# A change to a kernel

A Trainium2 kernel in raw Bass. Each change is traced through the code before it is run; then its result is given, and at the end why.

## The inputs

The reference program's inputs, by name, type and shape:

~~~text
x: float32 [16, 56, 128]
ctx_1024: float32 [16, 1500, 128]
mask_Bx1xSxS2_if1: int32 [16, 1, 56, 1500]
g_xattn: float32 [2]
g_ffn: float32 [2]
L0_xattn_Wv: float32 [8, 8]
L0_xattn_Wk: float32 [8, 8]
L0_xattn_Wq: float32 [8, 8]
L0_xattn_Wo: float32 [128, 128]
L0_xattn_bo: float32 [128]
L0_ffn_gate_w: float32 [128, 8]
L0_ffn_sh_gate: float32 [128, 256]
L0_ffn_sh_up: float32 [128, 256]
L0_ffn_sh_down: float32 [256, 128]
L0_ffn_rt_gate: float32 [8, 128, 256]
L0_ffn_rt_up: float32 [8, 128, 256]
L0_ffn_rt_down: float32 [8, 256, 128]
L1_xattn_Wq: float32 [1024, 128]
L1_xattn_bq: float32 [1024]
L1_xattn_Wkv: float32 [2048, 128]
L1_xattn_bkv: float32 [2048]
L1_xattn_Wo: float32 [128, 1024]
L1_xattn_bo: float32 [128]
L1_ffn_w_gate: float32 [512, 128]
L1_ffn_w_up: float32 [512, 128]
L1_ffn_w_down: float32 [128, 512]
~~~

## The kernel

This version passes the check below. Parts that the changes do not touch are left out, as marked.

~~~python
import concourse.bass as bass
from concourse import mybir
from contextlib import ExitStack
import math
import struct
F32 = mybir.dt.float32
F16 = mybir.dt.float16
BF16 = mybir.dt.bfloat16
I32 = mybir.dt.int32
ALU = mybir.AluOpType
ACT = mybir.ActivationFunctionType
AX = mybir.AxisListType
def wait(engine, semaphore, value):
    if not isinstance(value, int) or value > 0:
        engine.wait_ge(semaphore, value)
def flamingo_kernel(nc, x, ctx_in, mask, g_xattn, g_ffn,
                    wv0, wk0, wq0, wo0, bo0, gate_w, sh_gate, sh_up, sh_down, rt_gate, rt_up, rt_down,
                    wq1, bq1, wkv1, bkv1, wo1, bo1, w_gate, w_up, w_down, out):
    B, S, E = x.shape
    S2 = ctx_in.shape[1]
    H = 16
# ... lines 22 to 25 left out
    ROWS = H * S
    NTOK = B * S
    TT = NTOK // 128
    HALF = NTOK // 2
# ... lines 30 to 41 left out
    NE = gate_w.shape[1]
    INNER0 = sh_gate.shape[1]
    IC = INNER0 // 128
    INNER1 = w_gate.shape[0]
    JC = INNER1 // 128
# ... lines 47 to 51 left out
    W_SCALE = 2.0 ** 8
    ROUND = 1.5 * 2.0 ** 23
    LAST = B // 2 - 1
    EARLY = (B - 2) * S // 128
    ctx = ExitStack()
    with ctx:
# ... lines 58 to 60 left out
        def sem(name):
            if name not in sems:
                sems[name] = ctx.enter_context(nc.semaphore(name))
            return sems[name]
        ident = sb("ident", [128, 128])
# ... lines 66 to 75 left out
        expert_row = sb("expert_row", [NE, NE, 128], F16)
        x_tok = sb("x_tok", [128, TT, E])
        x_norm = sb("x_norm", [128, TT, E])
        x_norm_t = sb("x_norm_t", [128, NTOK])
# ... lines 80 to 82 left out
        block_t = sb("block_t", [128, NTOK])
        gates = sb("gates", [128, 4])
        tanh_g = sb("tanh_g", [128, 4])
# ... lines 86 to 92 left out
        logits = sb("logits", [128, TT, NE])
# ... lines 94 to 96 left out
        one_hot = sb("one_hot", [128, TT, NE])
        one_hot_t = sb("one_hot_t", [NE, NTOK], F16)
# ... lines 99 to 107 left out
        ident_b = sb("ident_b", [128, 128], BF16)
# ... lines 109 to 124 left out
        at = [0]
        def carve(shape, dt=F32):
            size = 1
            for n in shape[1:]:
                size *= n
            words = size if dt in (F32, I32) else (size + 1) // 2
            t = region[0:shape[0], at[0]:at[0] + words]
            at[0] += words
            assert at[0] <= REGION, at[0]
            if dt is not F32:
                t = t.bitcast(dt)
            if len(shape) > 2:
                dims = [f"d{n}" for n in range(len(shape) - 1)]
                t = t.rearrange(f"p ({' '.join(dims)}) -> p {' '.join(dims)}", **dict(zip(dims, shape[1:])))
            return t
# ... lines 140 to 153 left out
        at[0] = split_at
# ... lines 155 to 165 left out
        at[0] = before_p0
# ... lines 167 to 173 left out
        at[0] = 0
# ... lines 175 to 181 left out
        g_split = carve([128, NE + 1, 2, INNER0], F16)
        u_split = carve([128, NE + 1, 2, INNER0], F16)
        scores_dead = at[0]
        d_split = carve([128, NE + 1, 2, IC, 128], F16)
        at[0] = 0
        q1 = carve([128, 2, B, ROWS], F16)
# ... lines 188 to 196 left out
        before_p1 = at[0]
        p1 = [carve([128, 2, KC, 128 * (b - a)], F16) for a, b in GROUPS1]
        u1 = carve([128, 2, ROWS])
        at[0] = before_p1
        a1_w = carve([128, H, 128])
        xs_split = carve([128, 2, NTOK], F16)
        xn_split = carve([128, 2, NTOK], F16)
        x_exp = [carve([128, 2, 512], F16) for _ in range(2)]
# ... lines 205 to 211 stand in the diff
        tern_words = words // 2
        halves1 = [t.bitcast(F16).rearrange("p (n c k) -> p n c k", n=2, c=KC)
                   for t in (u_flat[:, tern_words:tern_words + KC * 128], wg_sb[:].rearrange("p n j h -> p (n j h)"))]
        w_tern, w_tern_t = (t.bitcast(BF16).rearrange("p (n j h) -> p n j h", n=3, j=JC)
                            for t in (g_flat[:, words:words + words // 2], u_flat[:, 0:words // 2]))
        at[0] = 0
        xq = carve([128, TT, E], BF16)
# ... lines 219 to 227 left out
        bank = ctx.enter_context(nc.psum_tensor("bank", [128, 8, 512], F32))
        U_BANK = 7
        T_BANK = 6
        def score_banks1(par, t):
            first = 3 * ((t + par) % 2)
# ... lines 233 to 276 left out
        def wait_apart(engine, name, *waits):
            for semaphore, count in waits:
                wait(engine, semaphore, count)
            engine.sem_inc(sem(f"passed_{name}"), 1)
# ... lines 281 to 288 left out
        def per_use(b, par, n):
            if isinstance(b, int):
                return ((b - par) // 2 + 1) * n
# ... lines 292 to 299 stand in the diff
            return bank[:, T_BANK, 128 * (t % 4):128 * (t % 4 + 1)]
        def late_turned(t):
            return bank[:, 7, 128:256]
        LATE_AT = 3
        assert EARLY == TT - 1
        def in_bank_7(t):
# ... lines 306 to 336 left out
        def sync_keep(sp, b, par, third):
            if third == 0:
                wait_apart(sp, "sp", (sem("pv_done1"), 4 * (b - 1)))
            part = slice(4 * third, 4 * third + 4)
# ... lines 341 to 343 left out
        def sync_turn1(sp, b, par, t):
            grp = 0 if t < GROUPS1[1][0] else 1
            first = GROUPS1[grp][0]
# ... lines 347 to 365 left out
        def _(sp):
# ... lines 367 to 423 left out
            sp.wait_ge(sem("w_tern"), 3)
# ... lines 425 to 450 left out
        def pool_rstd(pool, number, tiles_before, tiles):
            a, z = tiles
            pool.wait_ge(sem("ln_var"), tiles_before + z - a)
            pool.tensor_scalar(rstd[:, a:z], mean_var[:, a:z, 1], EPS, None, ALU.add).then_inc(sem("ln_eps"), 1)
            pool.wait_ge(sem("ln_eps"), number + 1)
            pool.tensor_tensor(rstd[:, a:z], rstd[:, a:z], half_neg[:, a:z], ALU.pow).then_inc(sem("ln_rstd"), 1)
# ... lines 457 to 461 left out
        def _(pool):
# ... lines 463 to 537 left out
            def layer0(b, par, first, last):
# ... lines 539 to 550 left out
                if isinstance(b, int) and b >= B - 2:
                    pool.wait_ge(sem("in_ffn0"), 16 * 5)
                    w = (g_w, u_w)[b - (B - 2)]
                    pool.tensor_scalar(w[:], w[:], W_SCALE, None, ALU.mult).then_inc(sem("gu_scaled"), 1)
# ... lines 555 to 564 stand in the diff
            pool_rstd(pool, 1, TT, (0, TT))
            pool.wait_ge(sem("ln_norm"), 2 * TT)
            low_weights(1)
            low_weights(2)
# ... lines 569 to 585 stand in the diff
                    pool_high1(pool, b, par, t)
            batches(pool, layer1)
            pool_rstd(pool, 4, 3 * TT, (0, EARLY))
            pool_rstd(pool, 5, 3 * TT + EARLY, (EARLY, TT))
        def pe_norm_t(pe, layer):
            pe.wait_ge(sem("ln_norm"), TT * (layer + 1))
            wait(pe, sem("const"), 1)
# ... lines 593 to 595 left out
        def pe_block_turn(pe, ready, tiles, where, name="block_ready"):
            pe.wait_ge(sem(name), ready)
            for t in tiles:
                pe.transpose(where(t), block_t[:, 128 * t:128 * (t + 1)], ident[:]).then_inc(sem("block_turned"), 1)
        def pe_norm_half(pe, tiles):
            pe.wait_ge(sem("ln_norm"), TT * 2 + tiles[-1] + 1)
            for t in tiles:
                pe.transpose(in_bank_7(t), x_norm[:, t, :], ident[:]).then_inc(sem("ln_turned"), 1)
# ... lines 604 to 681 left out
                pe.wait_ge(sem("residual"), 2 * TT + (4 if t == 3 else EARLY))
# ... lines 683 to 700 left out
                pe.wait_ge(sem("residual"), 2 * TT + 4)
# ... lines 702 to 712 left out
        def pe_pv1(pe, b, par, grp, first, end):
            a, z = GROUPS1[grp]
            cols = 128 * (z - a)
# ... lines 716 to 729 left out
        def _(pe):
# ... lines 731 to 738 left out
            for n in range(2 * H):
                h, half = n // 2, n % 2
# ... lines 741 to 818 left out
            pe.wait_ge(sem("residual"), TT)
# ... lines 820 to 822 left out
            pe_norm_t(pe, 1)
# ... lines 824 to 866 stand in the diff
            for k in range(8):
# ... lines 868 to 925 stand in the diff
            def layer1(b, par, first, last):
                for t in range(T1):
                    if t < T1 - 1:
                        pe_scores1(pe, b, par, t + 1)
                    elif not last:
# ... lines 931 to 991 left out
                    pe.wait_ge(sem("residual"), 3 * TT)
# ... lines 993 to 1002 left out
            for t in range(TT):
                if t + 1 < TT:
                    if t + 1 == EARLY:
                        pe.wait_ge(sem("xq_t"), 2)
                    up1(t + 1)
# ... lines 1008 to 1014 stand in the diff
                act.wait_ge(sem("ln_turned"), TT * layer + (4 if n == 0 else TT))
                cols = 512 if n == 0 else NTOK - 512
                act.copy(x_norm_t[:, 512 * n:512 * n + cols], bank[:, n, 0:cols]).then_inc(sem("ln_t"), 1)
        def act_exp0(act, b, par, h, i):
            act.wait_ge(sem("st0"), b * (2 * NP) + (NP * h + i + 1))
            act.activation(p0[:, 2 * i:2 * i + 2, :], ring0("s", h, i)[0:KP, :, 0:HALF_ROWS], ACT.Exp, scale=SCALE0)\
                .then_inc(sem("exp0"), 1)
        def act_u0(act, b, par, h):
# ... lines 1023 to 1026 left out
            act.copy(u_raw[h][:], bank[:, U_BANK, 0:R0]).then_inc(sem("u_raw0"), 1)
# ... lines 1028 to 1041 left out
        def act_high1(act, b, par, t, u):
            grp = 0 if t < GROUPS1[1][0] else 1
            at = t - GROUPS1[grp][0]
# ... lines 1045 to 1063 left out
        def _(act):
# ... lines 1065 to 1069 left out
            act.activation(tanh_g[:], gates[:], ACT.Tanh).then_inc(sem("tanh_g"), 1)
# ... lines 1071 to 1073 left out
            for n in range(2 * H):
                h, half = n // 2, n % 2
# ... lines 1076 to 1078 left out
                if n == 10:
                    act.wait_ge(sem("w0_made"), 3)
                    act.copy(out0_w[:].rearrange("p a e -> p (a e)"), bank[:, 4, :]).then_inc(sem("w0_sb"), 1)
            load_table(ACT.Exp)
            def layer0(b, par, first, last):
                for h in range(2):
                    for i in range(NP):
                        if i == NP - 1 and (h == 1 or not first):
# ... lines 1087 to 1089 left out
                            act_context0(act, b + 1, 1 - par, i // 2, ring0("prep", i // 2))
                        if h == 0 and i == 1 and par == 1 and not (isinstance(b, int) and b < 3):
# ... lines 1092 to 1098 stand in the diff
            act.wait_ge(sem("gu_scaled"), 2)
            act.wait_ge(sem("st0"), B * 2 * NP)
            gu_high(0)
            gu_high(1)
            act_block0(act, B, ring0("spread", 1))
            act.wait_ge(sem("block_done0"), B)
            act.sem_inc(sem("block_ready"), 1)
            gu_high(2)
            act.wait_ge(sem("w1_turned"), 1)
            for n in range(2):
                act.copy(wo1_t[:, 4 * n:4 * n + 4, :].rearrange("p a b -> p (a b)"), bank[:, 3 + n, :]).then_inc(sem("w1_t"), 1)
            def heads_out(dst, two, k, n, name, scale):
                act.activation(dst[:].rearrange("p (k two) e -> p two k e", two=2)[:, two, 4 * k:4 * k + 4, :],
                               bank[:, n, :].rearrange("p (k e) -> p k e", k=4), ACT.Copy, scale=scale).then_inc(sem(name), 1)
            for i, (k, two, n) in enumerate(((0, 0, 7), (0, 1, 2), (1, 0, 0), (1, 1, 1))):
# ... lines 1114 to 1199 stand in the diff
                    if t == 0 and not first:
                        act_inverse1(act, b - 1, 1)
# ... lines 1202 to 1204 left out
                    has_turn = not (first and t == 0)
                    proj = t == T1 - 1 and par == 0 and not first
# ... lines 1207 to 1241 left out
                    act.sem_inc(sem("block_ready"), 1)
# ... lines 1243 to 1245 left out
        def dve_stats(dve, layer, tiles):
            for t in tiles:
                if layer == 0:
                    dve.wait_ge(sem("in_x"), 16)
                else:
                    dve.wait_ge(sem("residual"), TT * (layer - 1) + t + 1)
                dve.bn_stats(stats[:, t, :], x_tok[:, t, :]).then_inc(sem("ln_stats"), 1)
            for t in tiles:
                dve.wait_ge(sem("ln_stats"), TT * layer + t + 1)
                dve.bn_aggr(mean_var[:, t, :], stats[:, t, :]).then_inc(sem("ln_var"), 1)
        def dve_norm(dve, number, tiles):
            dve.wait_ge(sem("ln_rstd"), number + 1)
            for t in tiles:
                dve.tensor_scalar(x_norm[:, t, :], x_tok[:, t, :], mean_var[:, t, 0:1], rstd[:, t:t + 1],
                                  ALU.subtract, ALU.mult).then_inc(sem("ln_norm"), 1)
        def dve_residual(dve, turned, gate, tiles, where):
            dve.wait_ge(sem("block_turned"), turned)
            for t in tiles:
                dve.scalar_tensor_tensor(x_tok[:, t, :], where(t), tanh_g[:, gate:gate + 1], x_tok[:, t, :],
                                         ALU.mult, ALU.add).then_inc(sem("residual"), 1)
        def dve_max0(dve, b, par, t):
# ... lines 1267 to 1269 left out
            dve.tensor_tensor_reduce(out=masked.rearrange("p (a k) -> p a k", a=3),
                                     in0=bank[0:R0, 0:3, 0:4 * KP],
                                     in1=mask_bias[par][:].rearrange("p (a c) k -> p a (c k)", a=3),
                                     scale=-1.0, scalar=3.0e38, op0=ALU.add, op1=ALU.min,
# ... lines 1274 to 1315 left out
        def dve_low1(dve, b, par, t):
# ... lines 1317 to 1320 left out
            half = halves1[(t + par) % 2]
# ... lines 1322 to 1324 left out
        def _(dve):
# ... lines 1326 to 1353 left out
            for n in range(2 * H):
                h, half = n // 2, n % 2
# ... lines 1356 to 1382 left out
                dve_inv0(dve, B - 1, h, ring0("spread", h))
            dve.wait_ge(sem("tanh_g"), 1)
# ... lines 1385 to 1392 stand in the diff
            top_b = top[:].unsqueeze(2).broadcast_to((128, TT, NE))
            id_b = expert_id[:].unsqueeze(1).broadcast_to((128, TT, NE))
            dve.tensor_tensor(is_top[:], logits[:], top_b, ALU.is_equal).then_inc(sem("route"), 1)
            dve.wait_ge(sem("route"), 2)
            dve.tensor_tensor(is_top[:], is_top[:], id_b, ALU.mult).then_inc(sem("route"), 1)
            dve.wait_ge(sem("route"), 3)
            dve.tensor_reduce(first_top[:], is_top[:], AX.X, ALU.min).then_inc(sem("route"), 1)
            dve.wait_ge(sem("route"), 4)
            dve.tensor_tensor(one_hot[:], id_b, first_top[:].unsqueeze(2).broadcast_to((128, TT, NE)),
                              ALU.is_equal).then_inc(sem("one_hot"), 1)
            dve.wait_ge(sem("score_exp"), 1)
            dve.tensor_scalar(score[:], score[:], 1.0, None, ALU.add).then_inc(sem("route"), 1)
            dve.wait_ge(sem("route"), 5)
            dve.reciprocal(score[:], score[:]).then_inc(sem("route"), 1)
            dve.wait_ge(sem("route"), 6)
# ... lines 1408 to 1433 stand in the diff
                    dve.wait_ge(sem("gu_low"), 6)
                if step < 3:
                    dve.tensor_reduce(abs_sum[:, step:step + 1], wg_sb[:, step].rearrange("p a b -> p (a b)"), AX.X, ALU.add,
                                      apply_absolute_value=True).then_inc(sem("w_abs"), 1)
                elif step == 3:
                    dve.wait_ge(sem("w_abs_all"), 1)
                    dve.tensor_scalar(w_mean[:], bank[:, 7, 0:3], 1.0 / (INNER1 * E), 1e-5, ALU.mult, ALU.max)\
                        .then_inc(sem("w_q"), 1)
                    dve.wait_ge(sem("w_q"), 1)
                    dve.reciprocal(w_scale[:], w_mean[:]).then_inc(sem("w_q"), 1)
                    dve.tensor_tensor(down_scale[:], w_mean[:, 2:3], tanh_g[:, 3:4], ALU.mult).then_inc(sem("w_q"), 1)
                    dve.wait_ge(sem("w_q"), 3)
                else:
                    n = (step - 4) // 3
                    w, r = wg_sb[:, n], w_round[:, n]
                    if step % 3 == 1:
                        dve.tensor_scalar(r, w, w_scale[:, n:n + 1], ROUND, ALU.mult, ALU.add).then_inc(sem("w_q"), 1)
                    elif step % 3 == 2:
                        dve.wait_ge(sem("w_q"), 2 * n + 4)
                        dve.tensor_scalar(r, r, -ROUND, 1.0, ALU.add, ALU.min).then_inc(sem("w_q"), 1)
# ... lines 1454 to 1488 stand in the diff
                    dve.memset(half[:, n, :, KP:128], 0.0).then_inc(sem("const_set"), 1)
            dve.memset(lift[:], LIFT).then_inc(sem("const_set"), 1)
            dve.wait_ge(sem("const_set"), 9)
            dve_max1(dve, 0, 0, 0)
            def layer1(b, par, first, last):
                for t in range(T1):
                    nxt = (b, par, t + 1) if t < T1 - 1 else (b + 1, 1 - par, 0)
# ... lines 1496 to 1504 stand in the diff
                    dve_low1(dve, b, par, t)
                    if last and t == 5:
                        dve_stats(dve, 3, range(EARLY))
                    if last and t == T1 - 1:
                        dve_norm(dve, 4, range(EARLY))
            batches(dve, layer1)
            def quantise(call, a, z):
                dve.wait_ge(sem("ln_norm"), 3 * TT + z)
                done = 9 * call
                amax, scale, x = x_amax[:, a:z], x_qscale[:, a:z], x_norm[:, a:z]
                dve.tensor_reduce(amax, x, AX.X, ALU.max, apply_absolute_value=True).then_inc(sem("xq_s"), 1)
                dve.wait_ge(sem("xq_s"), done + 1)
# ... lines 1517 to 1526 left out
                dve.wait_ge(sem("xq_s"), done + 7)
                dve.tensor_scalar(x, x, ROUND, None, ALU.add).then_inc(sem("xq_s"), 1)
                dve.wait_ge(sem("xq_s"), done + 8)
                dve.tensor_scalar(x, x, -ROUND, 127.0, ALU.add, ALU.min).then_inc(sem("xq_s"), 1)
                dve.wait_ge(sem("xq_s"), done + 9)
                dve.tensor_scalar(xq[:, a:z], x, -128.0, None, ALU.max).then_inc(sem("xq"), 1)
            dve_scale1(dve, B - 1, 1, 0)
            quantise(0, 0, EARLY)
            dve_scale1(dve, B - 1, 1, 1)
            def finish(t):
                dve.wait_ge(sem("down1"), t + 1)
                dve.scalar_tensor_tensor(x_tok[:, t, :], bank[:, 6 + t % 2, 0:128], h_deq[:, t:t + 1], x_tok[:, t, :],
# ... lines 1539 to 1545 stand in the diff
                    quantise(1, EARLY, TT)
                dve.wait_ge(sem("up1"), 2 * t + 2)
                dve.wait_ge(sem("silu1"), t + 1)
                a = act1[:, t % 2, :]
                dve.scalar_tensor_tensor(a, bank[:, 2 * (t % 2) + 1, :], x_deq[:, t, 1:2], silu1[:, t % 2, :],
                                         ALU.mult, ALU.mult).then_inc(sem("act1"), 1)
# ... lines 1552 to 1587 left out
~~~

## The check

Each version is built for the chip and then run in the instruction-level simulator with its race detector on. The run must end, and the outputs must be finite and agree with the reference within bounds. A version can fail by a data race, a semaphore race, a deadlock, NaN or inf, wrong values, a read of memory that it has not written, or a refusal by the build. The simulator fills memory that was never written with NaN and refuses most reads of bytes that still belong to an earlier tile.

## Change 1, to the kernel above

~~~diff
--- before.py
+++ after.py
@@ -205,7 +205,10 @@
         hot_mask = [carve([128, 512], F16) for _ in range(2)]
         silu0 = carve([128, 2, 512])
         act0 = carve([128, 2, 512])
-        act_split = [carve([128, 2, 512], F16) for _ in range(3)]
+        act_split = [carve([128, 2, 512], F16) for _ in range(6)]
+        picked = carve([128, E])
+        hot_g = carve([128, TT, NE])
+        shared_g = carve([128, 1])
         g_flat, u_flat = (w[:].rearrange("p e i -> p (e i)") for w in (g_w, u_w))
         words = 3 * JC * 128
         w_round = g_flat[:, 0:words].rearrange("p (n j h) -> p n j h", n=3, j=JC)
@@ -292,8 +295,16 @@
             return (b - par) * (n // 2) + n
         def tern_turned(n):
             return bank[:, 7, :].bitcast(BF16)[:, 512 * (n % 2):512 * (n % 2 + 1)]
-        UNITS0 = 2 * (NE + 1) * IC
         FFN_HALVES = [(0, 512), (512, NTOK)]
+        UNITS0 = [(half, shared, ic) for shared in (True, False) for half in range(2) for ic in range(IC)]
+        THIRDS = (2, 0, 1)
+        PICKS = NE + 1
+        def gate_bank(q):
+            return 1 + 2 * (q % 3)
+        def act_of(shared, half, ic):
+            return act_split[2 * half + ic if shared else 2 * IC + ic]
+        def shared_down():
+            return bank[:, 0, 384:512]
         def in_banks_56(t):
             return bank[:, 5 + t // 4, 128 * (t % 4):128 * (t % 4 + 1)]
         def early_turned(t):
@@ -555,10 +566,11 @@
             batches(pool, layer0)
             divide0(B - 1, 1, 0)
             divide0(B - 1, 1, 1)
-            def low_weights(third):
+            def low_weights(n_third):
+                third = THIRDS[n_third]
                 part = slice(3 * third, 3 * third + 3)
                 for n, (w, split) in enumerate(((g_w, g_split), (u_w, u_split))):
-                    pool.wait_ge(sem("gu_high"), 2 * third + n + 1)
+                    pool.wait_ge(sem("gu_high"), 2 * n_third + n + 1)
                     pool.tensor_tensor(split[:, part, 1, :], w[:, part, :], split[:, part, 0, :], ALU.subtract)\
                         .then_inc(sem("gu_low"), 1)
             low_weights(0)
@@ -569,17 +581,17 @@
             def expert_tokens(r):
                 a, z = FFN_HALVES[r // NE]
                 pool.wait_ge(sem("hot_mask"), r + 1)
-                if r >= 2:
-                    n = (r - 2) + (r - 2) // NE
-                    pool.wait_ge(sem("up0"), 2 * IC * (n + 1))
+                if r - 2 == NE - 1:
+                    pool.wait_ge(sem("up0"), 2 * 3 * IC)
+                elif r >= 2:
+                    pool.wait_ge(sem("x_used"), r - 1 - (1 if r - 2 >= NE else 0))
                 pool.tensor_tensor(x_exp[r % 2][:, :, 0:z - a], xs_split[:, :, a:z],
                                    hot_mask[r % 2][:, 0:z - a].unsqueeze(1).broadcast_to((128, 2, z - a)), ALU.mult)\
                     .then_inc(sem("x_exp"), 1)
             pool.wait_ge(sem("xs_t"), 4)
             for r in range(2 * NE):
-                if r == NE + 6:
-                    pool_rstd(pool, 2, 2 * TT, (0, 4))
                 expert_tokens(r)
+            pool_rstd(pool, 2, 2 * TT, (0, 4))
             pool_rstd(pool, 3, 2 * TT + 4, (4, TT))
             def layer1(b, par, first, last):
                 for t in range(T1):
@@ -824,43 +836,66 @@
             pe.wait_ge(sem("in_ffn0"), 16 * 5)
             pe.wait_ge(sem("ln_t"), 4)
             for t in range(TT):
-                last = pe.matmul(bank[:, 2, NE * t:NE * (t + 1)], x_norm_t[:, 128 * t:128 * (t + 1)],
+                last = pe.matmul(bank[:, 7, NE * t:NE * (t + 1)], x_norm_t[:, 128 * t:128 * (t + 1)],
                                  gate_w_sb[:], start=True, stop=True)
             last.then_inc(sem("logits"), 1)
+            def gate_up(q, e, moving, first, last_e, name):
+                half, shared, ic = UNITS0[q]
+                a, z = FFN_HALVES[half]
+                if first:
+                    wait(pe, sem("act0"), q - 2)
+                for at, w in ((0, g_split), (1, u_split)):
+                    for wl, xl in ((0, 0), (0, 1), (1, 0)):
+                        last = pe.matmul(bank[:, gate_bank(q) + at, 0:z - a], w[:, e, wl, 128 * ic:128 * (ic + 1)], moving[xl],
+                                         start=(first and wl + xl == 0), stop=(last_e and wl == 1))
+                    if last_e:
+                        last.then_inc(sem("up0"), 1)
+                if name is not None:
+                    last.then_inc(sem(name), 1)
+            def shared_unit(q):
+                a, z = FFN_HALVES[UNITS0[q][0]]
+                gate_up(q, NE, [xn_split[:, xl, a:z] for xl in range(2)], True, True, None)
+            def hot_rows(r):
+                half, e = r // NE, r % NE
+                a, z = FFN_HALVES[half]
+                wait(pe, sem("hot_mask"), r)
+                pe.matmul(bank[:, 0, 0:z - a], expert_row[:, e, :], one_hot_t[:, a:z],
+                          start=True, stop=True).then_inc(sem("hot_rows"), 1)
+            def down(t):
+                half = t // 4
+                pe.wait_ge(sem("act_low"), len(UNITS0) - 2 * (1 - half))
+                if t == 0:
+                    pe.wait_ge(sem("d_low"), 3)
+                wait(pe, sem("picked"), PICKS * t)
+                tok = slice(128 * (t % 4), 128 * (t % 4 + 1))
+                for ic in range(IC):
+                    for al, wl in ((0, 0), (0, 1), (1, 0)):
+                        begin, end = ic + al + wl == 0, ic == IC - 1 and al == 1
+                        for k in range(2):
+                            pe.matmul(bank[:, 5 + k, :].rearrange("p (e h) -> p e h", e=4), act_of(False, half, ic)[:, al, tok],
+                                      d_split[:, 4 * k:4 * k + 4, wl, ic, :], start=begin, stop=end)
+                        last = pe.matmul(shared_down(), act_of(True, half, ic)[:, al, tok], d_split[:, NE, wl, ic, :],
+                                         start=begin, stop=end)
+                last.then_inc(sem("down0"), 1)
+            def turn_ternary(pe, n):
+                pe.wait_ge(sem("w_tern"), n + 1)
+                for j in range(JC):
+                    last = pe.transpose(tern_turned(n)[:, 128 * j:128 * (j + 1)], w_tern[:, n, j, :], ident_b[:])
+                last.then_inc(sem("w_turned"), 1)
+            pe.wait_ge(sem("xn_t"), 4)
+            pe.wait_ge(sem("gu_low"), 2)
+            shared_unit(0)
             pe.wait_ge(sem("heads_sb"), 8)
+            shared_unit(1)
             pe.wait_ge(sem("one_hot"), 1)
             for t in range(TT):
-                last = pe.transpose(bank[0:NE, t // 4, 128 * (t % 4):128 * (t % 4 + 1)], one_hot[:, t, :], ident[:])
+                last = pe.transpose(bank[0:NE, 7 * (t // 4), 128 * (t % 4):128 * (t % 4 + 1)], one_hot[:, t, :], ident[:])
             last.then_inc(sem("hot_turned"), 1)
             pe.wait_ge(sem("x_scored"), 1)
             for t in range(TT):
                 last = pe.transpose(in_banks_56(t), x_norm[:, t, :], ident[:])
             last.then_inc(sem("xs_turned"), 1)
-            def hot_rows(n):
-                half, e = n // (NE + 1), n % (NE + 1)
-                if e < NE:
-                    a, z = FFN_HALVES[half]
-                    r = half * NE + e
-                    wait(pe, sem("hot_mask"), r)
-                    pe.matmul(bank[:, 0, 0:z - a], expert_row[:, e, :], one_hot_t[:, a:z],
-                              start=True, stop=True).then_inc(sem("hot_rows"), 1)
-            def down(m):
-                n, ic = m // IC, m % IC
-                half, e = n // (NE + 1), n % (NE + 1)
-                a, z = FFN_HALVES[half]
-                pe.wait_ge(sem("act_low"), m + 1)
-                if m == 0:
-                    pe.wait_ge(sem("d_low"), 3)
-                for wl, al in ((0, 0), (0, 1), (1, 0)):
-                    last = pe.matmul(bank[:, 5 + half, 0:z - a], d_split[:, e, wl, ic, :], act_split[m % 3][:, al, 0:z - a],
-                                     start=(e == 0 and ic == 0 and wl + al == 0), stop=(e == NE and ic == IC - 1 and wl == 1))
-                last.then_inc(sem("down0"), 1)
             pe.wait_ge(sem("hot_t"), 1)
-            def turn_ternary(pe, n):
-                pe.wait_ge(sem("w_tern"), n + 1)
-                for j in range(JC):
-                    last = pe.transpose(tern_turned(n)[:, 128 * j:128 * (j + 1)], w_tern[:, n, j, :], ident_b[:])
-                last.then_inc(sem("w_turned"), 1)
             hot_rows(0)
             for k in range(8):
                 last = pe.matmul(bank[:, 7, 2 * k:2 * k + 2], wk1_sb[:, k, :], bq1_pad[:, k, :], start=True, stop=True)
@@ -868,58 +903,50 @@
                 last = pe.matmul(bank[:, 7, H:H + 1], wo1_t[:, k, :], bv1_col[:, k:k + 1], start=(k == 0), stop=(k == 7))
             last.then_inc(sem("w1_bias"), 1)
             pe.wait_ge(sem("xs_t"), 4)
-            for m in range(UNITS0):
-                n, ic = m // IC, m % IC
-                half, e = n // (NE + 1), n % (NE + 1)
+            shared_unit(2)
+            hot_rows(1)
+            shared_unit(3)
+            for r in range(2 * NE):
+                half, e = r // NE, r % NE
                 a, z = FFN_HALVES[half]
-                if ic == 0:
-                    if n + 1 < 2 * (NE + 1):
-                        hot_rows(n + 1)
-                    if e < NE:
-                        pe.wait_ge(sem("x_exp"), half * NE + e + 1)
-                    if half == 0 and e % 3 == 0:
-                        pe.wait_ge(sem("gu_low"), 2 * (e // 3) + 2)
-                    if n == NE:
-                        pe.wait_ge(sem("xn_t"), 3)
-                wait(pe, sem("act0"), m - 1)
-                for w, at in ((g_split, 0), (u_split, 1)):
-                    for wl, xl in ((0, 0), (0, 1), (1, 0)):
-                        moving = x_exp[(half * NE + e) % 2][:, xl, 0:z - a] if e < NE else xn_split[:, xl, a:z]
-                        last = pe.matmul(bank[:, 1 + 2 * (m % 2) + at, 0:z - a], w[:, e, wl, 128 * ic:128 * (ic + 1)], moving,
-                                         start=(wl + xl == 0), stop=(wl == 1))
-                    last.then_inc(sem("up0"), 1)
-                if m >= 2:
-                    down(m - 2)
-                if m == 5:
+                pe.wait_ge(sem("x_exp"), r + 1)
+                if half == 0 and e in (0, 3):
+                    pe.wait_ge(sem("gu_low"), 2 * (e // 3) + 4)
+                if r + 2 < 2 * NE:
+                    hot_rows(r + 2)
+                moving = [x_exp[r % 2][:, xl, 0:z - a] for xl in range(2)]
+                for ic in range(IC):
+                    gate_up(2 * IC + IC * half + ic, e, moving, e == 0, e == NE - 1,
+                            "x_used" if ic == IC - 1 and e < NE - 1 else None)
+                if r == 2:
                     pe.wait_ge(sem("bias1"), 2)
                     pe.wait_ge(sem("w_abs"), 3)
                     pe.matmul(bank[:, 7, 0:3], ones_f[:], abs_sum[:], start=True, stop=True).then_inc(sem("w_abs_all"), 1)
-                if m == 18:
+                if NE + 1 <= r < NE + 5:
+                    down(r - NE - 1)
+                if r == NE + 4:
                     turn_ternary(pe, 0)
                     turn_ternary(pe, 1)
-                if m == 20:
+                if r == NE + 6:
                     pe.wait_ge(sem("w_t"), 2)
                     turn_ternary(pe, 2)
-                if m == UNITS0 // 2 + 5:
-                    pe.wait_ge(sem("w_t"), 3)
-                    pe_block_turn(pe, 2, range(4), in_bank_7)
-                if m == UNITS0 // 2 + 15:
-                    pe_norm_half(pe, range(4))
-            down(UNITS0 - 2)
-            down(UNITS0 - 1)
+            pe.wait_ge(sem("w_t"), 3)
+            pe_norm_half(pe, range(4))
             for n in range(2 * H):
                 h, half = n % H, n // H
                 if n == 0:
                     pe.wait_ge(sem("ln_t"), 5)
-                    pe.wait_ge(sem("act0"), UNITS0)
-                if n == 4:
-                    pe_block_turn(pe, 3, range(4, TT), in_bank_7)
+                    pe.wait_ge(sem("act0"), len(UNITS0) - 1)
+                if n == 2:
+                    pe.wait_ge(sem("act0"), len(UNITS0))
+                if n in (3, 5, 7):
+                    down(4 + (n - 3) // 2)
                 if n == H:
                     pe_norm_half(pe, range(4, TT))
                     pe.wait_ge(sem("ln_t"), 6)
                 if n >= 4:
                     pe.wait_ge(sem("q1_low"), n - 3)
-                pe.matmul(bank[:, n % 4, 0:HALF], a1_w[:, h, :], x_norm_t[:, HALF * half:HALF * (half + 1)],
+                pe.matmul(bank[:, 1 + n % 4, 0:HALF], a1_w[:, h, :], x_norm_t[:, HALF * half:HALF * (half + 1)],
                           start=True, stop=True).then_inc(sem("q1_made"), 1)
             pe.wait_ge(sem("q1_low"), 2 * H)
             pe_scores1(pe, 0, 0, 0)
@@ -1008,7 +1035,7 @@
                 if t == 0:
                     pe_proj1(pe, B)
                 if t == 1:
-                    pe_block_turn(pe, 4, range(EARLY, TT), late_turned)
+                    pe_block_turn(pe, 2, range(EARLY, TT), late_turned)
                 down1(t)
         def act_norm_t(act, layer):
             for n in range(2):
@@ -1092,7 +1119,8 @@
                             act_block0(act, b - 1, ring0("spread", 0))
             batches(act, layer0)
             act_u0(act, B - 1, 1, 1)
-            def gu_high(third):
+            def gu_high(n_third):
+                third = THIRDS[n_third]
                 part = slice(3 * third, 3 * third + 3)
                 for w, split in ((g_w, g_split), (u_w, u_split)):
                     act.copy(split[:, part, 0, :], w[:, part, :]).then_inc(sem("gu_high"), 1)
@@ -1114,86 +1142,93 @@
                 act.wait_ge(sem("heads_made"), i + 1)
                 heads_out(a1_w, two, k, n, "heads_sb", SCALE1)
             act_norm_t(act, 1)
+            for n, (a, z) in enumerate(FFN_HALVES):
+                act.copy(xn_split[:, 0, a:z], bank[:, n, 0:z - a]).then_inc(sem("xn_t"), 1)
             for i, (k, two, n) in enumerate(((0, 0, 3), (0, 1, 4), (1, 0, 5), (1, 1, 6))):
                 act.wait_ge(sem("heads_made"), i + 5)
                 heads_out(out1_w, two, k, n, "heads_sb", 1.0)
             act.wait_ge(sem("top"), 1)
             act.activation(score[:], top[:], ACT.Exp, scale=-1.0).then_inc(sem("score_exp"), 1)
             load_table(ACT.Silu)
-            act.wait_ge(sem("in_down0"), 32)
-            act.wait_ge(sem("block_ready"), 1)
-            for third in range(3):
+            def silu_out(q):
+                a, z = FFN_HALVES[UNITS0[q][0]]
+                act.wait_ge(sem("up0"), 2 * q + 1)
+                wait(act, sem("act0"), q - 1)
+                act.activation(silu0[:, q % 2, 0:z - a], bank[:, gate_bank(q), 0:z - a], ACT.Silu, scale=1.0 / W_SCALE)\
+                    .then_inc(sem("silu0"), 1)
+            def act_high(q):
+                half, shared, ic = UNITS0[q]
+                a, z = FFN_HALVES[half]
+                act.wait_ge(sem("act0"), q + 1)
+                if half == 1 and not shared:
+                    act.wait_ge(sem("down0"), 4)
+                act.copy(act_of(shared, half, ic)[:, 0, 0:z - a], act0[:, q % 2, 0:z - a]).then_inc(sem("act_high"), 1)
+            def hot_mask_out(r):
+                a, z = FFN_HALVES[r // NE]
+                act.wait_ge(sem("hot_rows"), r + 1)
+                wait(act, sem("x_exp"), r - 1)
+                act.copy(hot_mask[r % 2][:, 0:z - a], bank[:, 0, 0:z - a]).then_inc(sem("hot_mask"), 1)
+            def down_high(third):
                 part = slice(3 * third, 3 * third + 3)
                 act.activation(d_split[:, part, 0].rearrange("p e c h -> p e (c h)"),
                                d_w[:, part].rearrange("p e c h -> p e (c h)"), ACT.Copy, scale=W_SCALE)\
                     .then_inc(sem("d_high"), 1)
+            silu_out(0)
+            silu_out(1)
             act.wait_ge(sem("hot_turned"), 1)
             for n in range(2):
                 cols = 512 if n == 0 else NTOK - 512
-                last = act.copy(one_hot_t[:, 512 * n:512 * n + cols], bank[0:NE, n, 0:cols])
+                last = act.copy(one_hot_t[:, 512 * n:512 * n + cols], bank[0:NE, 7 * n, 0:cols])
             last.then_inc(sem("hot_t"), 1)
             act.wait_ge(sem("xs_turned"), 1)
             for a, z in FFN_HALVES:
                 act.copy(xs_split[:, 0, a:z], bank[:, 5 if a == 0 else 6, 0:z - a]).then_inc(sem("xs_t"), 1)
-            def hot_mask_out(n):
-                half, e = n // (NE + 1), n % (NE + 1)
-                if e < NE:
-                    a, z = FFN_HALVES[half]
-                    r = half * NE + e
-                    act.wait_ge(sem("hot_rows"), r + 1)
-                    wait(act, sem("x_exp"), r - 1)
-                    act.copy(hot_mask[r % 2][:, 0:z - a], bank[:, 0, 0:z - a]).then_inc(sem("hot_mask"), 1)
-            def act_high(m):
-                a, z = FFN_HALVES[m // (UNITS0 // 2)]
-                act.wait_ge(sem("act0"), m + 1)
-                wait(act, sem("down0"), m - 2)
-                act.copy(act_split[m % 3][:, 0, 0:z - a], act0[:, m % 2, 0:z - a]).then_inc(sem("act_high"), 1)
-            def block_out(half):
-                a, z = FFN_HALVES[half]
-                act.wait_ge(sem("down0"), (half + 1) * (UNITS0 // 2))
-                act.activation(block_t[:, a:z], bank[:, 5 + half, 0:z - a], ACT.Copy, scale=1.0 / W_SCALE)\
-                    .then_inc(sem("block_out"), 1)
-                act.wait_ge(sem("block_out"), half + 1)
-                act.sem_inc(sem("block_ready"), 1)
             def norm_half_out(tiles):
                 act.wait_ge(sem("ln_turned"), TT * 2 + tiles[-1] + 1)
-                act.wait_ge(sem("xn_t"), 3)
+                act.wait_ge(sem("xn_t"), 4)
                 act.copy(x_norm_t[:, 128 * tiles[0]:128 * (tiles[-1] + 1)], bank[:, 7, 0:128 * len(tiles)])\
                     .then_inc(sem("ln_t"), 1)
             hot_mask_out(0)
             act.wait_ge(sem("w1_bias"), 1)
             act.activation(q_bias[:], bank[:, 7, 0:H], ACT.Copy, scale=SCALE1).then_inc(sem("bias1"), 1)
             act.activation(bias1[:], bank[:, 7, H:H + 1], ACT.Identity, bias=bo1_col[:]).then_inc(sem("bias1"), 1)
-            act.copy(xn_split[:, 0, :], x_norm_t[:]).then_inc(sem("xn_t"), 1)
-            for m in range(UNITS0):
-                a, z = FFN_HALVES[m // (UNITS0 // 2)]
-                act.wait_ge(sem("up0"), 2 * m + 1)
-                wait(act, sem("act0"), m - 1)
-                act.activation(silu0[:, m % 2, 0:z - a], bank[:, 1 + 2 * (m % 2), 0:z - a], ACT.Silu, scale=1.0 / W_SCALE)\
-                    .then_inc(sem("silu0"), 1)
-                if m % IC == 0 and m // IC + 1 < 2 * (NE + 1):
-                    hot_mask_out(m // IC + 1)
-                if m >= 1:
-                    act_high(m - 1)
-                if m == UNITS0 // 2 + 2:
-                    block_out(0)
-                if m in (19, 21):
-                    for n in ((0, 1), (2,))[(m - 19) // 2]:
+            act_high(0)
+            act_high(1)
+            hot_mask_out(1)
+            for q in (2, 3):
+                silu_out(q)
+            for q in (2, 3):
+                act_high(q)
+            act.wait_ge(sem("in_down0"), 32)
+            act.wait_ge(sem("block_ready"), 1)
+            for r in range(2 * NE):
+                if r == NE:
+                    silu_out(4)
+                    silu_out(5)
+                if r + 2 < 2 * NE:
+                    hot_mask_out(r + 2)
+                if 1 <= r < 4:
+                    down_high(r - 1)
+                if r == NE:
+                    act_high(4)
+                    act_high(5)
+                if r in (NE + 4, NE + 6):
+                    for n in ((0, 1), (2,))[(r - NE - 4) // 2]:
                         act.wait_ge(sem("w_turned"), n + 1)
                         act.copy(w_tern_t[:, n].rearrange("p a b -> p (a b)"), tern_turned(n)).then_inc(sem("w_t"), 1)
-                if m == UNITS0 // 2 + 16:
-                    norm_half_out(range(4))
-            act_high(UNITS0 - 1)
+            silu_out(6)
+            silu_out(7)
+            norm_half_out(range(4))
+            act_high(6)
+            act_high(7)
             for n in range(2 * H):
                 h, half = n % H, n // H
                 if n == H:
                     norm_half_out(range(4, TT))
                 act.wait_ge(sem("q1_made"), n + 1)
                 act.activation(q1[:, 0, 8 * half:8 * half + 8, S * h:S * (h + 1)],
-                               bank[:, n % 4, 0:HALF].rearrange("p (b s) -> p b s", s=S), ACT.Identity,
+                               bank[:, 1 + n % 4, 0:HALF].rearrange("p (b s) -> p b s", s=S), ACT.Identity,
                                bias=q_bias[:, h:h + 1]).then_inc(sem("q1_high"), 1)
-                if n == 1:
-                    block_out(1)
             load_table(ACT.Exp)
             def layer1(b, par, first, last):
                 for t in range(T1):
@@ -1385,8 +1420,12 @@
             dve_residual(dve, TT, 0, range(TT), in_banks_56)
             dve_stats(dve, 1, range(TT))
             dve_norm(dve, 1, range(TT))
+            dve.wait_ge(sem("xn_t"), 2)
+            for n, (a, z) in enumerate(FFN_HALVES):
+                dve.tensor_tensor(xn_split[:, 1, a:z], bank[:, n, 0:z - a], xn_split[:, 0, a:z], ALU.subtract)\
+                    .then_inc(sem("xn_t"), 1)
             dve.wait_ge(sem("logits"), 1)
-            dve.tensor_copy(logits[:].rearrange("p t e -> p (t e)"), bank[:, 2, 0:TT * NE]).then_inc(sem("route"), 1)
+            dve.tensor_copy(logits[:].rearrange("p t e -> p (t e)"), bank[:, 7, 0:TT * NE]).then_inc(sem("route"), 1)
             dve.wait_ge(sem("route"), 1)
             dve.tensor_reduce(top[:], logits[:], AX.X, ALU.max).then_inc(sem("top"), 1)
             dve.wait_ge(sem("top"), 1)
@@ -1408,26 +1447,65 @@
             dve.wait_ge(sem("ln_turned"), 2 * TT)
             dve.tensor_tensor(x_norm[:], x_norm[:], score[:].unsqueeze(2).broadcast_to((128, TT, E)), ALU.mult)\
                 .then_inc(sem("x_scored"), 1)
-            dve.wait_ge(sem("xs_t"), 2)
-            for a, z in FFN_HALVES:
-                dve.tensor_tensor(xs_split[:, 1, a:z], bank[:, 5 if a == 0 else 6, 0:z - a], xs_split[:, 0, a:z], ALU.subtract)\
-                    .then_inc(sem("xs_t"), 1)
-            for third in range(3):
+            dve.tensor_scalar(hot_g[:].rearrange("p t e -> p (t e)"), one_hot[:].rearrange("p t e -> p (t e)"),
+                              tanh_g[:, 2:3], 1.0 / W_SCALE, ALU.mult, ALU.mult).then_inc(sem("hot_g"), 1)
+            dve.tensor_scalar(shared_g[:], tanh_g[:, 2:3], 1.0 / W_SCALE, None, ALU.mult).then_inc(sem("hot_g"), 1)
+            def act_up(q):
+                a, z = FFN_HALVES[UNITS0[q][0]]
+                dve.wait_ge(sem("silu0"), q + 1)
+                dve.wait_ge(sem("up0"), 2 * q + 2)
+                wait(dve, sem("act_low"), q - 1)
+                dve.scalar_tensor_tensor(act0[:, q % 2, 0:z - a], bank[:, gate_bank(q) + 1, 0:z - a], 1.0 / W_SCALE,
+                                         silu0[:, q % 2, 0:z - a], ALU.mult, ALU.mult).then_inc(sem("act0"), 1)
+            def act_low(q):
+                half, shared, ic = UNITS0[q]
+                a, z = FFN_HALVES[half]
+                split = act_of(shared, half, ic)
+                dve.wait_ge(sem("act_high"), q + 1)
+                dve.tensor_tensor(split[:, 1, 0:z - a], act0[:, q % 2, 0:z - a], split[:, 0, 0:z - a],
+                                  ALU.subtract).then_inc(sem("act_low"), 1)
+            def down_low(third):
                 part = slice(3 * third, 3 * third + 3)
                 dve.wait_ge(sem("d_high"), third + 1)
                 dve.scalar_tensor_tensor(d_split[:, part, 1].rearrange("p e c h -> p e (c h)"),
                                          d_w[:, part].rearrange("p e c h -> p e (c h)"), W_SCALE,
                                          d_split[:, part, 0].rearrange("p e c h -> p e (c h)"), ALU.mult, ALU.subtract)\
                     .then_inc(sem("d_low"), 1)
-            dve.wait_ge(sem("xn_t"), 1)
+            def pick(t):
+                def of(e):
+                    return bank[:, 5 + e // 4, 128 * (e % 4):128 * (e % 4 + 1)]
+                done = PICKS * t
+                dve.wait_ge(sem("down0"), t + 1)
+                dve.wait_ge(sem("residual"), TT + t)
+                if t == 0:
+                    dve.wait_ge(sem("hot_g"), 2)
+                dve.tensor_scalar(picked[:], of(4), hot_g[:, t, 4:5], None, ALU.mult).then_inc(sem("picked"), 1)
+                dve.scalar_tensor_tensor(x_tok[:, t, :], of(0), hot_g[:, t, 0:1], x_tok[:, t, :],
+                                         ALU.mult, ALU.add).then_inc(sem("picked"), 1)
+                for e in range(1, 4):
+                    dve.wait_ge(sem("picked"), done + 2 * e - 1)
+                    dve.scalar_tensor_tensor(picked[:], of(4 + e), hot_g[:, t, 4 + e:5 + e], picked[:],
+                                             ALU.mult, ALU.add).then_inc(sem("picked"), 1)
+                    dve.wait_ge(sem("picked"), done + 2 * e)
+                    dve.scalar_tensor_tensor(x_tok[:, t, :], of(e), hot_g[:, t, e:e + 1], x_tok[:, t, :],
+                                             ALU.mult, ALU.add).then_inc(sem("picked"), 1)
+                dve.wait_ge(sem("picked"), done + 7)
+                dve.scalar_tensor_tensor(picked[:], shared_down(), shared_g[:], picked[:],
+                                         ALU.mult, ALU.add).then_inc(sem("picked"), 1)
+                dve.wait_ge(sem("picked"), done + 9)
+                dve.tensor_tensor(x_tok[:, t, :], x_tok[:, t, :], picked[:], ALU.add).then_inc(sem("residual"), 1)
+            act_up(0)
+            act_up(1)
+            dve.wait_ge(sem("xs_t"), 2)
             for a, z in FFN_HALVES:
-                dve.tensor_tensor(xn_split[:, 1, a:z], x_norm_t[:, a:z], xn_split[:, 0, a:z], ALU.subtract)\
-                    .then_inc(sem("xn_t"), 1)
-            def act_low(m):
-                a, z = FFN_HALVES[m // (UNITS0 // 2)]
-                dve.wait_ge(sem("act_high"), m + 1)
-                dve.tensor_tensor(act_split[m % 3][:, 1, 0:z - a], act0[:, m % 2, 0:z - a], act_split[m % 3][:, 0, 0:z - a],
-                                  ALU.subtract).then_inc(sem("act_low"), 1)
+                dve.tensor_tensor(xs_split[:, 1, a:z], bank[:, 5 if a == 0 else 6, 0:z - a], xs_split[:, 0, a:z], ALU.subtract)\
+                    .then_inc(sem("xs_t"), 1)
+            act_low(0)
+            act_low(1)
+            act_up(2)
+            act_up(3)
+            act_low(2)
+            act_low(3)
             def ternary(step):
                 if step == 0:
                     dve.wait_ge(sem("in_wf"), 48)
@@ -1454,35 +1532,33 @@
                     else:
                         dve.wait_ge(sem("w_q"), 2 * n + 5)
                         dve.tensor_scalar(w_tern[:, n], r, -1.0, None, ALU.max).then_inc(sem("w_tern"), 1)
-            for m in range(UNITS0):
-                a, z = FFN_HALVES[m // (UNITS0 // 2)]
-                if 2 <= m < 5:
-                    ternary(m - 2)
-                if 6 <= m < 16:
-                    ternary(m - 3)
-                dve.wait_ge(sem("silu0"), m + 1)
-                dve.wait_ge(sem("up0"), 2 * m + 2)
-                wait(dve, sem("act_low"), m - 1)
-                dve.scalar_tensor_tensor(act0[:, m % 2, 0:z - a], bank[:, 2 + 2 * (m % 2), 0:z - a], 1.0 / W_SCALE,
-                                         silu0[:, m % 2, 0:z - a], ALU.mult, ALU.mult).then_inc(sem("act0"), 1)
-                if m >= 1:
-                    act_low(m - 1)
-                if m == UNITS0 // 2 + 6:
-                    dve_residual(dve, TT + 4, 2, range(4), in_bank_7)
-                    dve_stats(dve, 2, range(4))
-                if m == UNITS0 // 2 + 12:
-                    dve_norm(dve, 2, range(4))
-            act_low(UNITS0 - 1)
+            for step in range(13):
+                ternary(step)
+                if step in (2, 5, 8):
+                    down_low(step // 3)
+            act_up(4)
+            act_up(5)
+            act_low(4)
+            act_low(5)
+            for t in range(4):
+                pick(t)
+            dve_stats(dve, 2, range(4))
+            dve_norm(dve, 2, range(4))
+            act_up(6)
+            act_up(7)
+            act_low(6)
+            act_low(7)
             for n in range(2 * H):
                 h, half = n % H, n // H
                 dve.wait_ge(sem("q1_high"), n + 1)
                 part = (slice(None), slice(8 * half, 8 * half + 8), slice(S * h, S * (h + 1)))
-                dve.scalar_tensor_tensor(q1[:, 1][part], bank[:, n % 4, 0:HALF].rearrange("p (b s) -> p b s", s=S),
+                dve.scalar_tensor_tensor(q1[:, 1][part], bank[:, 1 + n % 4, 0:HALF].rearrange("p (b s) -> p b s", s=S),
                                          q_bias[:, h:h + 1], q1[:, 0][part], ALU.add, ALU.subtract).then_inc(sem("q1_low"), 1)
-                if n == 4:
-                    dve_residual(dve, 2 * TT, 2, range(4, TT), in_bank_7)
+                if n in (3, 5, 7):
+                    pick(4 + (n - 3) // 2)
+                if n == 7:
                     dve_stats(dve, 2, range(4, TT))
-                if n == 9:
+                if n == 11:
                     dve_norm(dve, 3, range(4, TT))
             for half in halves1:
                 for n in range(2):
@@ -1496,9 +1572,9 @@
                     if t in (2, 5) and not first:
                         dve_scale1(dve, b - 1, 1 - par, 0 if t == 2 else 1)
                     if last and t == 4:
-                        dve_residual(dve, 2 * TT + 4, 1, range(4), early_turned)
+                        dve_residual(dve, TT + 4, 1, range(4), early_turned)
                     if last and t == 5:
-                        dve_residual(dve, 2 * TT + EARLY, 1, range(4, EARLY), early_turned)
+                        dve_residual(dve, TT + EARLY, 1, range(4, EARLY), early_turned)
                     if not (last and t == T1 - 1):
                         dve_max1(dve, *nxt)
                     dve_inv1(dve, b, par, t)
@@ -1539,7 +1615,7 @@
                                          ALU.mult, ALU.add).then_inc(sem("final"), 1)
             for t in range(TT):
                 if t == 2:
-                    dve_residual(dve, 3 * TT, 1, range(EARLY, TT), late_turned)
+                    dve_residual(dve, 2 * TT, 1, range(EARLY, TT), late_turned)
                     dve_stats(dve, 3, range(EARLY, TT))
                 if t == LATE_AT:
                     dve_norm(dve, 5, range(EARLY, TT))
~~~

### Trace

1. Hunks, in order.
- Carves: `act_split` 3→6; new `picked`, `hot_g`, `shared_g`.
- Helpers: `UNITS0` becomes a list; adds `THIRDS`, `gate_bank`, `act_of`, `shared_down` (bank 0, columns 384:512).
- Pool: thirds reordered; `x_exp` reuse gated by `up0`/`x_used`; `pool_rstd` 2 moved after the tokens.
- PE: logits to bank 7; gate/up sums over experts; `down(t)` per token tile into banks 5, 6, 0; q1 uses banks 1 to 4.
- ACT: `xn_split` is copied from banks 0 and 1; new silu, high and mask order; `block_out` gone.
- DVE: `xn_t` from PSUM, `hot_g`, `pick`, and new ternary order.
- Later counts: `block_ready` 4→2, `block_turned` 2*TT+…→TT+….

2. Constants. `down(4 + (n - 3) // 2)` for n = 3, 5, 7 gives t = 4, 5, 6, so TT = 7 and NTOK = 896, with half widths 512 and 384. `8 * half + 8` gives B = 16 and S = 56. Six `act_split` entries with `2 * IC + ic` give IC = 2; nine weight slots in thirds give NE = 8. `UNITS0` is q0,1 shared half 0; q2,3 shared half 1; q4,5 routed half 0; q6,7 routed half 1.

3. Weight thirds. `low_weights(0)` handles slots 6 to 8, including the shared slot 8. PE waits `gu_low` 2 before `shared_unit(0)`, 4 at e = 0 and 6 at e = 3. Slots 6 and 7 are covered by the first. The counts match.

4. `xn_split`. ACT reads banks 0 and 1 after `act_norm_t(act, 1)` waited `ln_turned`; DVE subtracts after `xn_t` 2. PE waits `xn_t` 4 before bank 1 is rewritten by q0, and the bank 0 transposes come later. Each DVE subtract has one PSUM input. Its bytes are now written earlier than w1_bias; whether an older tenant is still live depends on carves that are left out.

5. Gate banks: q0 1,2; q1 3,4; q2 5,6; q3 1,2; q4 3,4; q5 5,6; q6 1,2; q7 3,4. `wait(pe, sem("act0"), q - 2)` requires unit q-3 finished: q3 needs 1, q5 needs 3, q7 needs 5. Does q2 overwrite the xs transposes? `pe.wait_ge(sem("xs_t"), 4)` precedes it. q1 follows `heads_sb` 8, which releases banks 3 to 6. Within q4 and q5 only e = 0 has `start`, each in its own banks, so clearing a zero region harms neither sum.

6. `x_exp` reuse. `x_used` rises for e < 7. At r = 2 the wait is 1. At r = 9 the use of r = 7 is awaited through `up0` 12, which is q5 complete. At r = 10 it is 10-1-1 = 8, seven from half 0 plus r = 8. At r = 15 it is 13, through r = 13. No instruction carries both increments, because `name` is set only for e < NE-1.

7. Bank 7: logits, read by `route` 1; hot transposes after `one_hot`; bias matmuls after `hot_t`; absolute sums after `bias1` 2; ternary turns after `w_tern`, which follows DVE's read; norm halves after `w_t` 3. Ordered throughout.

8. Bank 0 is shared. Half 0 masks use 0:512, but `down(0)` comes at r = 9, after `hot_rows(11)` waited `hot_mask` 11; from then on masks use 0:384 and `shared_down` 384:512. The bytes are disjoint, and the shared sum is issued contiguously in PE order, so `hot_rows` with `start` cannot fall inside it. Could it be a bank conflict? ACT may read the mask while `down` writes, and DVE may read `shared_down` while the next `hot_rows` writes; nothing orders either pair. The Trainium skill says such same-bank accesses collide on the chip even at disjoint columns. The check is the simulator's detector. The removed m == 18 code issued `turn_ternary(pe, 0)` then `(pe, 1)` into two halves of bank 7 while ACT could read the first after `w_turned` 1, and that version passed. This points to detection by bytes, but leaves a residual risk.

9. `down` and `pick`. `down(0)` waits `act_low` 6, so q5 has left banks 5 and 6, and `d_low` 3. `down(t)` waits `picked` 9t. `pick` increments 1+1+6+1 = 9, and the ninth reads `shared_down`, the last PSUM read. Its own waits are done+1…done+7 and done+9, each covering the last write of `picked` or `x_tok`. The next pick waits `residual` TT+t, so `picked` is free. Operands: one PSUM input plus SBUF, legal on DVE.

10. `act_split` reuse: routed halves share entries 4 and 5; `act.wait_ge(sem("down0"), 4)` holds q6 and q7 until tiles 0 to 3 are consumed. Shared entries are unique. The `silu0` and `act0` waits of q-1 guard depth 2.

11. Deadlock by hand. First trips: ACT silu 0 and 1, then hot and xs copies; DVE act_up 0 and 1, then the xs lows; PE q2; `hot_rows(1)`; ACT mask 1. No ring. Middle: DVE ternary step 3 waits on PE r = 2, which needs only masks from ACT and tokens from Pool; `down_low` needs ACT r = 1 to 3. At r = 8 ACT's silu 4 and 5 need `up0` 9 and 11, already given at r = 7; PE's q7 needs `act0` 5 from DVE. At r = 12 `down(3)` needs `picked` 27. Last: `pool_rstd` 2 follows token 15, which needs `x_used` 13; DVE norm 2, PE norm half, ACT copy, then `ln_t` 5. PE n = 7 needs `picked` 54 from pick(5) at DVE n = 5. All close.

12. q1 banks: n = 0, 1 use banks 1, 2 after `act0` 7; n = 2 uses bank 3 after `act0` 8. Scores follow `q1_low` 2H, after every pick.

13. `d_split` under q1. `down(4)` to `down(6)` now run while q1 is being written, and `q1` starts at `at[0] = 0`, overlaying earlier carves. One F16 plane is 16*896/2 = 7168 words; n < 16 writes words 0:3584 and 7168:10752. g, u and d splits are 2304 words each. With nothing carved before `g_split`, `d_split` is 4608:6912, untouched until n = 16, whose write follows `q1_made` 17 and so `down(6)`. The carves before `g_split` are left out, so its true offset is not settled. Growth is 1536+128+56+1 = 1721 words; the total cannot be formed.

14. Values: `hot_g` and `shared_g` carry 1/W_SCALE against scaled `d_split`; masked tokens summed over experts give the chosen expert's gate and up, and `pick` selects its down result. `block_turned` is now TT, TT+4, TT+6, 2TT, matching four, two and one later transposes.

15. Weighing: no printed line gives a certain failure. The riskiest new access is `down(4..6)` reading `d_split` beside q1 writes; `q1_made` closes the n ≥ 16 part, subject to the hidden offset. Next is bank 0 shared at disjoint columns. Forecast: it passes, with a data race the likeliest alternative.

Verdict before the run: it passes the check (chance of passing: 69 in 100).

### Result

The version failed with a data race.

~~~text
PsumBankConflict: PSUM bank conflict (core 0): PE WRITE(bank) and the earlier Activation READ(bank) both use PSUM bank 0, partitions 0-31, and nothing orders them: the earlier instruction is Activation instruction #357 and engine PE is only synchronized with Activation instructions through #356.
Prior Instruction I-6792 : ACT TensorCopy wait:S[x_exp]>=10 out=[dt.float16@region_set+55296:[[70144, 128], [1, 384]]] in=[dt.float32@bank_set:[[4096, 128], [1, 384]]]  update:S[hot_mask]++1
Current Instruction I-3826 :  PE Matmult out=[dt.float32@bank_set+384:[[4096, 128], [1, 128]]] in=[dt.float16@region_set+28160:[[70144, 128], [1, 128]], dt.float16@region_set+59904:[[70144, 128], [1, 128]]] start_tensor_calc=True stop_tensor_calc=False tile_size=(128, 128) tile_position=(0, 0) 
~~~

## Trying a fix

Step 8 named this pair: Activation's mask 11 copy (`x_exp` 10) against PE's `down(0)` at `bank_set+384`. This repair orders `down` after `hot_mask`, later `hot_rows` after `picked`, and, the same slip in bank 7, ACT's first ternary read after `w_turned` 2.

~~~diff
--- before.py
+++ after.py
@@ -860,4 +860,5 @@
                 a, z = FFN_HALVES[half]
                 wait(pe, sem("hot_mask"), r)
+                wait(pe, sem("picked"), PICKS * (r - NE - 3))
                 pe.matmul(bank[:, 0, 0:z - a], expert_row[:, e, :], one_hot_t[:, a:z],
                           start=True, stop=True).then_inc(sem("hot_rows"), 1)
@@ -868,4 +869,5 @@
                     pe.wait_ge(sem("d_low"), 3)
                 wait(pe, sem("picked"), PICKS * t)
+                pe.wait_ge(sem("hot_mask"), min(NE + 4 + t, 2 * NE))
                 tok = slice(128 * (t % 4), 128 * (t % 4 + 1))
                 for ic in range(IC):
@@ -1215,5 +1217,5 @@
                 if r in (NE + 4, NE + 6):
                     for n in ((0, 1), (2,))[(r - NE - 4) // 2]:
-                        act.wait_ge(sem("w_turned"), n + 1)
+                        act.wait_ge(sem("w_turned"), max(n + 1, 2))
                         act.copy(w_tern_t[:, n].rearrange("p a b -> p (a b)"), tern_turned(n)).then_inc(sem("w_t"), 1)
             silu_out(6)
~~~

`down(0)` now waits for mask 11's read, `hot_mask` 12, and `hot_rows(12)` for `pick(0)`, `picked` 9; both counts advance with each tile. ACT reads bank 7 only after both ternary turns. The new risk is a ring, but mask 11 needs only token 9, and `pick(0)` needs only `down(0)` and earlier DVE work. Left-out carves and later phases could still hide a second fault, so a pass is likely, not certain. Chance of passing: 80 in 100.

The patched version passed the check.

The run confirms that the patched version passes, though not on a chip. The patch cures the fault and keeps the shared sum in bank 0. Among the overlaps given up are `down` with a mask copy, `hot_rows` 12 to 15 and their mask copies with `pick`, and a ternary copy with the second turn. "mask 11 needs only token 9" is false: it also waits `hot_rows` 12, which PE issues before `down(0)`, so no ring follows. "both counts advance with each tile" is false for the last tiles: from `down(4)` on the `hot_mask` count stays at 16, because no mask follows mask 15. The `picked` and `w_turned` hunks were not tested alone.

## Why change 1 failed

The rule, from the message and the Trainium skill's PSUM page: two engines must be ordered per bank and 32-partition quadrant, whatever the columns.

In the original kernel's unit loop bank 0 took only `hot_rows`, guarded by `hot_mask`; `down` wrote `5 + half`. A chip is exposed as well: that page measured TensorE writes against ScalarE reads colliding at disjoint columns, with wrong data and status 1004. This kernel on a chip: not run.

The trace in hindsight. Step 8 reached the exact pair, said "nothing orders either pair", then discounted it because the removed `m == 18` code supposedly had ACT reading one half of bank 7 during `turn_ternary(pe, 1)`. That premise was unchecked and false. At m = 19 ACT first ran `act.wait_ge(sem("up0"), 2 * m + 1)`, value 39, which PE raised only after both turns. So nothing supported detection by bytes, and the cited bank rule stood.

Step 7's "Ordered throughout" is false too. In the failing version ACT at `NE + 4` has only passed `hot_rows(14)`, issued before the turns. After `w_turned` 1 its copy may overlap `turn_ternary(pe, 1)` in bank 7. Step 8's DVE pair, `pick` reading `shared_down()` against a later `hot_rows`, was also real. Neither was reported by the run, which stopped earlier. The patched version has neither: `max(n + 1, 2)` orders the first, and the `picked` wait in `hot_rows` the second. Step 8 missed a third pair in bank 0: in the failing version nothing orders ACT's copy of mask 12 against `pick(0)`, and two engines that both read one bank and quadrant collide too. The patch orders this pair as well, since `hot_rows(12)` now follows `pick(0)`.

Step 15's "no printed line gives a certain failure" falls with step 8. Step 11's "needs only masks from ACT and tokens from Pool" leaves out PE's waits for `bias1` 2 and `w_abs` 3 at r = 2; both are raised before DVE's step 3, so no ring follows.

To carry over. When a change puts a second use into free columns of a PSUM bank, check order between engines per bank and quadrant. Before taking an older version's pass as evidence of a lax checker, look for the wait that ordered it.
